# A change to a kernel

A Trainium2 kernel in raw Bass. Each change is traced through the code before it is run; then its result is given, and at the end why.

## The inputs

From the reference program:

~~~python
kernel_name = 'mk_xattn_seq_d2_seqx_r8_e36e69'
~~~

The reference program's inputs, by name, type and shape:

~~~text
x: float32 [64, 128, 128]
ctx_1024: float32 [64, 77, 128]
mask_Bx1xSxS2_fk0: float32 [64, 1, 128, 77]
L0_xattn_Wq: float32 [128, 128]
L0_xattn_bq: float32 [128]
L0_xattn_Wk: float32 [128, 128]
L0_xattn_bk: float32 [128]
L0_xattn_Wv: float32 [128, 128]
L0_xattn_bv: float32 [128]
L0_xattn_Wo: float32 [128, 128]
L0_xattn_bo: float32 [128]
L0_xattn_gamma: float32 [128]
L0_xattn_beta: float32 [128]
L1_xattn_attn_norm_w: float32 [128]
L1_xattn_to_qkv_w: float32 [128, 3072]
L1_xattn_to_out_w: float32 [1024, 128]
L1_xattn_persist_mem: float32 [16, 16, 64]
L1_xattn_mem_pool_norm_w: float32 [128]
L1_xattn_to_mem_tokens_w: float32 [128, 128]
L1_xattn_ff_norm_w: float32 [128]
L1_xattn_ff_w1: float32 [128, 682]
L1_xattn_ff_b1: float32 [682]
L1_xattn_ff_w2: float32 [341, 128]
L1_xattn_ff_b2: float32 [128]
~~~

## The kernel

This version passes the check below. Parts that the changes do not touch are left out, as marked.

~~~python
from contextlib import ExitStack
from functools import partial
import numpy as np
import concourse.bass as bass
from concourse import mybir
ALU = mybir.AluOpType
ACT = mybir.ActivationFunctionType
F32 = mybir.dt.float32
BF16 = mybir.dt.bfloat16
F32R = mybir.dt.float32r
AX_X = mybir.AxisListType.X
B, S, D = 64, 128, 128
S2 = 77
H = 16
HD0 = D // H
GROUP = 4
DH = 64
INNER = H * DH
PAIRS = H // 2
SEG = 64
NSEG = S // SEG
NPM, NM = 16, 16
PRE = 1 + NPM
KEYS = SEG + PRE
VW = DH + 1
DFF = 341
FCH = 3
FROWS = [128, 128, DFF - 256]
LN_EPS, RMS_EPS = 1e-5, 1.1920929e-07
CLAMP = 50.0
BANK = 512
NEG = -1e30
CHUNKS = 4
QK = ("q0", "k0", "q1", "k1")
def banks(ctx, nc, psum, stage, first_bank, n_banks, tasks, same_bank=()):
    names = [t[0] for t in tasks]
    steps_on = [n > 0 and name not in same_bank for n, name in enumerate(names)]
    place = [sum(steps_on[:n + 1]) % n_banks for n in range(len(names))]
    fills = [ctx.enter_context(nc.semaphore(f"{stage}_bank{first_bank + n}_filled")) for n in range(n_banks)]
    def in_bank_of(task):
        n = names.index(task)
        users = [m for m in range(len(names)) if place[m] == place[n]]
        return users, users.index(n)
    def at(task):
        return psum[:, first_bank + place[names.index(task)], :]
    def fill(task):
        return fills[place[names.index(task)]]
    def is_filled(task, seq):
        users, position = in_bank_of(task)
        return fill(task), seq * len(users) + (position + 1)
    def is_free(task, seq):
        users, position = in_bank_of(task)
        _, read, k, per_seq = tasks[users[position - 1]]
        if position > 0:
            return read, seq * per_seq + k
        return read, 0 if first(seq) else seq * per_seq + (k - per_seq)
    return at, fill, is_filled, is_free
def steps(semaphore, *names):
    return semaphore, lambda name, seq: seq * len(names) + (names.index(name) + 1)
def wait(eng, signal_count):
    signal, count = signal_count
    if not (isinstance(count, int) and count <= 0):
        eng.wait_ge(signal, count)
def passed(eng, signal):
    eng.sem_inc(signal, 1)
def first(seq):
    return isinstance(seq, int) and seq == 0
def build(nc, x, ctx_in, mask, cross_pack, cols_pack, rows_pack, to_qkv_w, to_out_w, persist_mem, to_mem_tokens_w, ff_w1, ff_w2,
          c_rope, c_tables, c_select, out):
    with ExitStack() as ctx:
        def sb(name, shape, dt=F32):
            return ctx.enter_context(nc.sbuf_tensor(name, shape, dt))
        def sem(name):
            return ctx.enter_context(nc.semaphore(name))
        psum = ctx.enter_context(nc.psum_tensor("psum", [128, 8, BANK], F32))
        memv_dram = nc.dram_tensor("memv_dram", (B, INNER), F32, kind="Internal").ap()
        cross_w = sb("cross_w", [128, 5 * D + 2 * GROUP])
        wq, wk, wv, wo, ident = (cross_w[:, D * n:D * (n + 1)] for n in range(5))
        wqkv = sb("wqkv", [D, 3 * INNER])
        wqkv_hi, wqkv_lo = (sb(n, [D, 3 * INNER], F32R) for n in ("wqkv_hi", "wqkv_lo"))
# ... lines 81 to 85 left out
        BQ, BK, BV, NW, PW, FW = range(6)
# ... lines 87 to 89 left out
        bo_rep, ga_rep, be_rep, b2_rep = (rows[:, n, :] for n in range(4))
        ident_b = sb("ident_b", [128, 128], BF16)
        rope = sb("rope", [128, 2, DH])
        headmask = cross_w[:, 5 * D:].rearrange("p (a b) -> p a b", a=2)
        head_bias = sb("head_bias", [128, 2, GROUP])
        causal_b = sb("causal_b", [128, SEG], BF16)
        select_b = sb("select_b", [128, H * NSEG, KEYS], BF16)
        stack_b = sb("stack_b", [128, SEG], BF16)
        shift_b = sb("shift_b", [128, SEG], BF16)
        x_sb = sb("x_sb", [S, D])
        ctx_sb = sb("ctx_sb", [S2, D])
        mask_sb = sb("mask_sb", [S, S2])
        xT = sb("xT", [D, S])
        ctxT = sb("ctxT", [D, S2])
        wT = sb("wT", [S2, S])
        xb = sb("xb", [S, D])
        q0T = sb("q0T", [D, S])
        k0T = sb("k0T", [D, S2])
        q0T_hi, k0T_hi = sb("q0T_hi", [D, S], F32R), sb("k0T_hi", [D, S2], F32R)
        q0T_rest, k0T_rest = sb("q0T_rest", [D, S]), sb("k0T_rest", [D, S2])
        qmask_hi, qmask_lo = (sb(n, [D, GROUP, S], F32R) for n in ("qmask_hi", "qmask_lo"))
        kmask_hi, kmask_lo = (sb(n, [D, GROUP, S2], F32R) for n in ("kmask_hi", "kmask_lo"))
        VB = 4 * HD0 + 40
        v0 = sb("v0", [S2, 4, 4, VB])
        z0 = sb("z0", [S2, H, S])
        rden0 = sb("rden0", [128, 2, S])
        c0T = sb("c0T", [D, S])
# ... lines 117 to 148 left out
        HALF = (S2 + 1) // 2
# ... lines 150 to 152 left out
        stage2 = sb("stage2", [128, 3 * SEG])
        table_in = sb("table_in", [1, 1])
        nhalf = sb("nhalf", [128, 1])
        pm_sb = sb("pm_sb", [NPM, INNER])
        pool_n = sb("pool_n", [B, 3, D])
        pool_st = sb("pool_st", [B, 4])
        pool_nT = sb("pool_nT", [D, B])
        memT = sb("memT", [D, B])
        memv = sb("memv", [B, INNER])
        cross_w_in = sem("cross_w_in")
        w_in = sem("w_in")
        ctx_all_in = [sem(f"ctx_all{k}_in") for k in range(CHUNKS)]
        ctx_sums_step = sem("ctx_sums_step")
        wqkv_in = sem("wqkv_in")
        pm_v_in = sem("pm_v_in")
        zeros_step = sem("zeros_step")
        zeros_set = sem("zeros_set")
        wqkv_hi_ready = sem("wqkv_hi_ready")
        wqkv_lo_ready = sem("wqkv_lo_ready")
        consts_cast = sem("consts_cast")
        setup_pe, setup_act, setup_dve, setup_pool = sem("setup_pe"), sem("setup_act"), sem("setup_dve"), sem("setup_pool")
        memv_stored = sem("memv_stored")
        dve_passed, pool_passed, sp_passed = sem("dve_passed"), sem("pool_passed"), sem("sp_passed")
        inputs_in = sem("inputs_in")
        inT_ready = sem("inT_ready")
        xb_ready = sem("xb_ready")
        qk0_ready = sem("qk0_ready")
        qkv0_ready = sem("qkv0_ready")
        rest0_step = sem("rest0_step")
        lo0_ready = sem("lo0_ready")
        z_ready = sem("z_ready")
        clip_ready = sem("clip_ready")
        exp0_ready = sem("exp0_ready")
        c0T_ready = sem("c0T_ready")
# ... lines 187 to 212 left out
        hnT_ready = sem("hnT_ready")
        x1b_ready = sem("x1b_ready")
        gate_ready = sem("gate_ready")
        sT_ready = sem("sT_ready")
        tanh_step = sem("tanh_step")
        silu_ready = sem("silu_ready")
        out_ready = sem("out_ready")
        out_stored = sem("out_stored")
        cross_at, cross_fill, cross_filled, cross_free = banks(ctx, nc, psum, "cross", 0, 2, [
            ("inT", inT_ready, 1, 1), ("qkv", qkv0_ready, 1, 1), *[(f"score{t}", z_ready, t + 1, 4) for t in range(4)],
            ("pv0", c0T_ready, 1, 2), ("pv1", c0T_ready, 2, 2), ("wo", r_ready, 1, 1)])
        self_at, self_fill, self_filled, self_free = banks(ctx, nc, psum, "self", 2, 4, [
            ("xnT", xnT_lo_ready, 1, 1), ("q0", rope_ready, 1, 4), ("k0", rope_ready, 2, 4), ("v0", v_ready, 1, 2),
            ("q1", rope_ready, 3, 4), ("k1", rope_ready, 4, 4),
            *[(f"{name}T", q_ready if name[0] == "q" else k_ready, int(name[1]) + 1, 2) for name in QK],
            ("v1", v_ready, 2, 2),
            *[(f"max{t}", max_ready, t + 1, 4) for t in range(4)],
            *[(f"score{t}", probs_ready, t + 1, 4) for t in range(3)],
            ("shift", shift_ready, 1, 1), ("score3", probs_ready, 4, 4),
            *[(f"pv{t}", o_ready, t + 1, 4) for t in range(4)]], same_bank=("score3",))
# ... lines 233 to 235 left out
        self_steps = steps(self_step, "hi", *[f"rden{t}" for t in range(4)])
        cross_loads = [(cross_w[:], cross_pack), (cols[:], cols_pack),
                       (rows[:].rearrange("p n d -> p (n d)"), rows_pack.rearrange("(a n) d -> a (n d)", a=1).broadcast_to([128, 4 * D]))]
        weight_loads = [
            (wmem[:], to_mem_tokens_w), (stage2[:], c_tables),
# ... lines 241 to 244 left out
        CROSS_WEIGHTS_IN, WEIGHTS_IN = 16 * len(cross_loads), 16 * len(weight_loads)
        chunk = [slice(HALF * k // CHUNKS, HALF * (k + 1) // CHUNKS) for k in range(CHUNKS)]
        def columns(name):
            lo = INNER * (name[0] == "k") + BANK * int(name[1])
            return slice(lo, lo + BANK)
        block = ctx.enter_context(nc.Block())
        def pipeline(eng, body, rest_of_setup):
            body(0, None, None)
            rest_of_setup()
            body(1, 0, None)
            body(2, 1, 0)
            with eng.Fori(1, B - 2) as i:
                body(i + 2, i + 1, i)
            body(None, B - 1, B - 2)
            body(None, None, B - 1)
        @block.sync
        def _(sp):
            for dst, src in cross_loads:
                sp.dma_start(dst, src).then_inc(cross_w_in, 16)
            def rest_of_setup():
                sp.dma_start(wqkv[:], to_qkv_w).then_inc(wqkv_in, 16)
                for k, tokens in enumerate(chunk):
                    for half in range(2):
                        n = min(tokens.stop, S2 - HALF * half) - tokens.start
                        lo = HALF * half + tokens.start
                        sp.dma_start(ctx_all[B * half:B * (half + 1), tokens.start:tokens.start + n, :],
                                     ctx_in[:, lo:lo + n, :]).then_inc(ctx_all_in[k], 16)
                for dst, src in weight_loads:
                    sp.dma_start(dst, src).then_inc(w_in, 16)
                sp.wait_ge(zeros_set, 3)
                for s in range(NSEG):
                    sp.dma_start(vall[s][SEG + 1:KEYS, 0:H * VW].rearrange("n (h w) -> n h w", h=H)[:, :, 0:DH],
                                 persist_mem.rearrange("h n d -> n h d")).then_inc(pm_v_in, 16)
            def store(f):
                sp.wait_ge(out_ready, f + 1)
                passed(sp, sp_passed)
                sp.dma_start(out[bass.ds(f, 1), :, :].rearrange("b s d -> (b s) d"), out_sb[:]).then_inc(out_stored, 16)
            def body(c, a, f):
                if c is not None:
                    if not first(c):
                        wait(sp, cross_filled("inT", c - 1))
                        passed(sp, sp_passed)
                    wait(sp, (xb_ready, c))
                    passed(sp, sp_passed)
                    sp.dma_start(x_sb[:], x[bass.ds(c, 1), :, :].rearrange("b s d -> (b s) d")).then_inc(inputs_in, 16)
                    sp.dma_start(ctx_sb[:], ctx_in[bass.ds(c, 1), :, :].rearrange("b s d -> (b s) d")).then_inc(inputs_in, 16)
                    sp.dma_start(mask_sb[:], mask[bass.ds(c, 1), :, :, :].rearrange("b u s k -> (b u s) k")).then_inc(inputs_in, 16)
                if a is not None:
                    if first(a):
                        sp.wait_ge(setup_act, 4)
                        sp.dma_start(memv_dram, memv[:]).then_inc(memv_stored, 16)
                        sp.wait_ge(memv_stored, 16)
                    else:
                        wait(sp, self_filled("pv3", a - 1))
                        passed(sp, sp_passed)
                    for s in range(NSEG):
                        sp.dma_start(vall[s][SEG:SEG + 1, 0:H * VW].rearrange("n (h w) -> n h w", h=H)[:, :, 0:DH],
                                     memv_dram[bass.ds(a, 1), :].rearrange("b (h d) -> b h d", h=H)).then_inc(memv_in, 16)
                if f is not None and not first(f):
                    store(f - 1)
            pipeline(sp, body, rest_of_setup)
            store(B - 1)
            sp.wait_ge(out_stored, 16 * B)
        @block.gpsimd
        def _(pool):
            nc.gpsimd.memset(nhalf[:], -0.5)
            for t in (v0, *vall, qpad, mt, half_gate, tanh_gate):
                nc.gpsimd.memset(t[:], 0.0).then_inc(zeros_step, 1)
            pool.wait_ge(zeros_step, 7)
            nc.gpsimd.memset(v0[:, :, :, 4 * HD0:5 * HD0], 1.0).then_inc(zeros_set, 1)
            for s in range(NSEG):
                nc.gpsimd.memset(vall[s][:, 0:H * VW].rearrange("n (h w) -> n h w", h=H)[:, :, DH:VW], 1.0).then_inc(zeros_step, 1)
            pool.wait_ge(zeros_step, 9)
            for s in range(NSEG):
                mem_col = vall[s][SEG:SEG + 1, 0:H * VW].rearrange("n (h w) -> n h w", h=H)[:, :, DH:VW]
                nc.gpsimd.memset(mem_col, float(NM)).then_inc(zeros_set, 1)
            pool.wait_ge(setup_dve, 1)
            def rest_of_setup():
                pass
            def body(c, a, f):
                def rotated(name):
                    pool.wait_ge(rope_ready, a * 4 + (QK.index(name) + 1))
                    sl = columns(name)
                    nc.gpsimd.tensor_tensor(ra[:, sl], ra[:, sl], rb[:, sl], ALU.add).then_inc(rot_ready, 1)
                def lower(which):
                    rest, lo, width = ((q0T_rest, qmask_lo, S), (k0T_rest, kmask_lo, S2))[which]
                    return nc.gpsimd.tensor_tensor(lo[:], headmask[:, which, :].unsqueeze(2).broadcast_to([D, GROUP, width]),
                                                   rest[:].unsqueeze(1).broadcast_to([D, GROUP, width]), ALU.mult)
                if c is not None:
                    pool.wait_ge(qk0_ready, c + 1)
                    nc.gpsimd.tensor_tensor(q0T_rest[:], q0T[:], q0T_hi[:].bitcast(F32), ALU.subtract)
                    nc.gpsimd.tensor_tensor(k0T_rest[:], k0T[:], k0T_hi[:].bitcast(F32), ALU.subtract).then_inc(rest0_step, 1)
                    pool.wait_ge(rest0_step, c + 1)
                    lower(1)
                if f is not None:
                    pool.wait_ge(ms1_ready, f + 1)
                    nc.gpsimd.tensor_tensor(st1[:, 2:3], st1[:, 0:1], nhalf[:], ALU.pow).then_inc(rms1_ready, 1)
                if c is not None:
                    lower(0).then_inc(lo0_ready, 1)
                if a is not None:
                    if first(a):
                        pool.wait_ge(setup_dve, 4)
                        nc.gpsimd.tensor_tensor(pool_st[:, 1:2], pool_st[:, 0:1], nhalf[0:B, :], ALU.pow).then_inc(setup_pool, 1)
                    for name in QK:
                        rotated(name)
                if a is not None:
                    if first(a):
                        pool.wait_ge(setup_act, 3)
                    else:
                        wait(pool, self_filled("score3", a - 1))
                    mk = memk[:, bass.ds(a, 1), :].rearrange("p b c -> p c b").unsqueeze(2).broadcast_to([128, PAIRS, NSEG, 1])
                    nc.gpsimd.tensor_copy(kall[:, :, :, SEG:SEG + 1], mk).then_inc(memk_ready, 1)
                if f is not None:
                    pool.wait_ge(gate_ready, f + 1)
                    wait(pool, (sT_ready, f))
                    nc.gpsimd.tensor_tensor(ug[:], tanh_gate[:], half_gate[:], ALU.mult).then_inc(tanh_step, 1)
                    pool.wait_ge(tanh_step, f + 1)
                    nc.gpsimd.tensor_tensor(ug[:], ug[:], half_gate[:], ALU.add).then_inc(silu_ready, 1)
                if c is not None:
                    pool.wait_ge(inputs_in, c * 48 + 48)
                    wait(pool, (xn_ready, c))
                    nc.gpsimd.tensor_tensor(xb[:], x_sb[:], bo_rep[:], ALU.add).then_inc(xb_ready, 1)
                    if first(c):
                        pool.wait_ge(wqkv_hi_ready, 1)
                        nc.gpsimd.tensor_tensor(wqkv_lo[:], wqkv[:], wqkv_hi[:].bitcast(F32), ALU.subtract).then_inc(wqkv_lo_ready, 1)
                if a is not None:
                    pool.wait_ge(xn_ready, a + 1)
                    wait(pool, (x1_ready, a))
                    passed(pool, pool_passed)
                    nc.gpsimd.tensor_scalar(y_keep[:], y[:], 1.0, 0.0, ALU.mult, ALU.add).then_inc(ykeep_ready, 1)
                if f is not None:
                    pool.wait_ge(x1_ready, f + 1)
                    wait(pool, (out_ready, f))
                    nc.gpsimd.tensor_tensor(x1b[:], x1[:], b2_rep[:], ALU.add).then_inc(x1b_ready, 1)
                if c is not None:
                    pool.wait_ge(var0_ready, c + 1)
                    nc.gpsimd.tensor_tensor(st0[:, 3:4], st0[:, 2:3], nhalf[:], ALU.pow).then_inc(rstd0_ready, 1)
                    pool.wait_ge(ms0_ready, c + 1)
                    nc.gpsimd.tensor_tensor(st0[:, 6:7], st0[:, 4:5], nhalf[:], ALU.pow).then_inc(rms0_ready, 1)
            pipeline(pool, body, rest_of_setup)
        @block.scalar
        def _(act):
            copy = lambda out, in_, **k: nc.scalar.activation(out, in_, ACT.Copy, **k)
            bank = lambda n: psum[:, n, :]
            act.wait_ge(zeros_step, 1)
            nc.scalar.activation(table_in[:], v0[0:1, 0, 0, 0:1], ACT.Exp)
            act.wait_ge(cross_w_in, CROSS_WEIGHTS_IN)
            act.wait_ge(setup_dve, 1)
            act.wait_ge(zeros_set, 3)
            def rest_of_setup():
                act.wait_ge(w_in, WEIGHTS_IN)
                for n in range(FCH):
                    nc.scalar.mul(half_bg[0:FROWS[n], n:n + 1], ff_bias[0:FROWS[n], 1, n:n + 1], 0.5)
            def memory_tokens():
                act.wait_ge(setup_pe, 3)
                copy(pool_nT[:], bank(6)[:, 0:B], scale=cols[:, PW:PW + 1]).then_inc(setup_act, 1)
                act.wait_ge(setup_pe, 4)
                copy(memT[:], bank(7)[:, 0:B]).then_inc(setup_act, 1)
                act.wait_ge(setup_pe, 5)
                copy(memk[:].rearrange("p b c -> p c b"), bank(6).rearrange("p (c b) -> p c b", c=PAIRS))
                copy(memv[:, 0:BANK], bank(7)[0:B, :], scale=float(NM)).then_inc(setup_act, 1)
                act.wait_ge(setup_pe, 6)
                copy(memv[:, BANK:2 * BANK], bank(6)[0:B, :], scale=float(NM))
                pk = bank(7)[:, 0:PAIRS * NPM].rearrange("p (c n) -> p c n", c=PAIRS)
                for s in range(NSEG):
                    last = copy(kall[:, :, s, SEG + 1:KEYS], pk)
                last.then_inc(setup_act, 1)
            def body(c, a, f):
                def values(t):
                    wait(act, self_filled(f"v{t}", a))
                    for s in range(NSEG):
                        dst = vall[s][0:SEG, VW * 8 * t:VW * 8 * (t + 1)].rearrange("n (h w) -> n h w", h=8)[:, :, 0:DH]
                        last = copy(dst, self_at(f"v{t}")[SEG * s:SEG * (s + 1), :].rearrange("n (h d) -> n h d", h=8))
                    last.then_inc(v_ready, 1)
                def turned(t):
                    wait(act, self_filled(f"q{t}T", a))
                    for h in range(2):
                        rows = slice(DH * h, DH * (h + 1))
                        last = copy(qpad[rows, 4 * t:4 * t + 4, :, h, :],
                                    self_at(f"q{t}T")[rows, :].rearrange("p (c s i) -> p c s i", c=4, s=NSEG))
                    last.then_inc(q_ready, 1)
                def heads(t):
                    wait(act, ff_filled(f"oT{t}", f))
                    copy(oT[:, 4 * t:4 * t + 4, :].rearrange("p c s -> p (c s)"), ff_at(f"oT{t}")).then_inc(oT_ready, 1)
                def exp_cross(t):
                    act.wait_ge(clip_ready, c * 4 + (t + 1))
                    zt = z0[:, 4 * t:4 * t + 4, :]
                    nc.scalar.activation(zt, zt, ACT.Exp, scale=float(HD0) ** -0.5).then_inc(exp0_ready, 1)
                if c is not None:
                    wait(act, cross_filled("inT", c))
                    wait(act, (z_ready, c * 4))
                    p = cross_at("inT")
                    copy(xT[:], p[:, 0:S])
                    copy(ctxT[:], p[:, S:S + S2])
                    copy(wT[:], p[0:S2, 256:256 + S], scale=0.5, bias=0.5).then_inc(inT_ready, 1)
                if a is not None:
                    wait(act, self_filled("xnT", a))
                    copy(xnT_hi[:], self_at("xnT")[:, 0:S], scale=cols[:, NW:NW + 1]).then_inc(xnT_hi_ready, 1)
                if f is not None:
                    heads(0)
                    heads(1)
                if c is not None:
                    wait(act, cross_filled("qkv", c))
                    p = cross_at("qkv")
                    for dst in (q0T, q0T_hi):
                        nc.scalar.activation(dst[:], p[:, 0:S], ACT.Identity, bias=cols[:, BQ:BQ + 1])
                    for dst in (k0T, k0T_hi):
                        last = nc.scalar.activation(dst[:], p[:, S:S + S2], ACT.Identity, bias=cols[:, BK:BK + 1])
                    last.then_inc(qk0_ready, 1)
                    for r in range(GROUP):
                        nc.scalar.activation(qmask_hi[:, r, :], p[:, 0:S], ACT.Identity,
                                             scale=headmask[:, 0, r:r + 1], bias=head_bias[:, 0, r:r + 1])
                    for g in range(GROUP):
                        nc.scalar.activation(kmask_hi[:, g, :], p[:, S:S + S2], ACT.Identity,
                                             scale=headmask[:, 1, g:g + 1], bias=head_bias[:, 1, g:g + 1])
                    copy(v0[:, :, :, 0:HD0], p[0:S2, 256:384].rearrange("k (g r d) -> k g r d", g=4, r=4)).then_inc(qkv0_ready, 1)
                if f is not None:
                    wait(act, ff_filled("hnT", f))
                    copy(hnT[:], ff_at("hnT")[:, 0:S], scale=cols[:, FW:FW + 1]).then_inc(hnT_ready, 1)
                if c is not None and first(c):
                    act.wait_ge(wqkv_in, 16)
                    copy(wqkv_hi[:], wqkv[:]).then_inc(wqkv_hi_ready, 1)
                if a is not None:
                    if first(a):
                        memory_tokens()
                    values(0)
                if f is not None:
                    wait(act, ff_filled("gate", f))
                    for n in range(FCH):
                        m = FROWS[n]
                        for dst, function in ((tanh_gate, ACT.Tanh), (half_gate, ACT.Identity)):
                            last = nc.scalar.activation(dst[0:m, n, :], ff_at("gate")[0:m, S * n:S * (n + 1)], function,
                                                        scale=0.5, bias=half_bg[0:m, n:n + 1])
                    last.then_inc(gate_ready, 1)
                if a is not None:
# ... lines 480 to 484 left out
                if a is not None:
                    turned(1)
                    values(1)
                    wait(act, self_filled("shift", a))
                    copy(shift_b[0:64, :], self_at("shift")[0:64, 0:SEG]).then_inc(shift_ready, 1)
                    for t in range(4):
                        wait(act, self_filled(f"score{t}", a))
                        nc.scalar.activation(probs[:, 2 * t:2 * t + 2, :, :, :].rearrange("k c s h i -> k (c s h i)"),
                                             self_at(f"score{t}")[0:KEYS, :], ACT.Exp, scale=float(DH) ** -0.5).then_inc(probs_ready, 1)
            pipeline(act, body, rest_of_setup)
        @block.vector
        def _(dve):
            V = nc.vector
            def then(ins, steps_of, name, seq):
                semaphore, done = steps_of
                ins.then_inc(semaphore, 1)
                wait(dve, (semaphore, done(name, seq)))
# ... lines 502 to 506 left out
            dve.wait_ge(zeros_set, 3)
            V.memset(ctx_all[B:2 * B, S2 - HALF:HALF, :], 0.0).then_inc(ctx_sums_step, 1)
            dve.wait_ge(ctx_sums_step, 1)
            def sum_tokens(k):
                dve.wait_ge(ctx_all_in[k], 32)
                V.reduce_sum(ctx_sums[:, k, :], ctx_all[:, chunk[k], :].rearrange("p s d -> p d s"), AX_X).then_inc(ctx_sums_step, 1)
            sum_tokens(0)
            sum_tokens(1)
            def rest_of_setup():
                sum_tokens(3)
                dve.wait_ge(ctx_sums_step, CHUNKS + 1)
                V.reduce_sum(ctx_sums[:, CHUNKS, :], ctx_sums[:, 0:CHUNKS, :].rearrange("p s d -> p d s"), AX_X).then_inc(setup_dve, 1)
                dve.wait_ge(w_in, WEIGHTS_IN)
            def context_means():
                dve.wait_ge(setup_pe, 2)
                V.tensor_scalar(pool_n[:, 0, :], psum[0:B, 7, 0:D], 1.0 / S2, None, ALU.mult).then_inc(setup_dve, 1)
                dve.wait_ge(setup_dve, 3)
                V.tensor_tensor_reduce(out=pool_n[:, 1, :], in0=pool_n[:, 0, :], in1=pool_n[:, 0, :], scale=1.0 / D, scalar=RMS_EPS,
                                       op0=ALU.mult, op1=ALU.add, accum_out=pool_st[:, 0:1]).then_inc(setup_dve, 1)
            def normalised_means():
                dve.wait_ge(setup_pool, 1)
                V.tensor_scalar(pool_n[:, 2, :], pool_n[:, 0, :], pool_st[:, 1:2], None, ALU.mult).then_inc(setup_dve, 1)
            def cast_tables():
                V.tensor_copy(ident_b[:], ident[:])
                V.tensor_copy(causal_b[:], stage2[:, 0:SEG])
                V.tensor_copy(stack_b[:], stage2[:, SEG:2 * SEG])
                V.tensor_copy(shift_b[:], stage2[:, 2 * SEG:3 * SEG])
                V.tensor_copy(select_b[:].rearrange("p n k -> p (n k)"), stage[:]).then_inc(consts_cast, 1)
            def body(c, a, f):
                def rotary(name):
                    wait(dve, self_filled(name, a))
                    sl = columns(name)
                    p = self_at(name).rearrange("n (h d) -> n h d", h=8)
                    V.tensor_tensor(ra[:, sl].rearrange("n (h d) -> n h d", h=8), p,
                                    rope[:, 0, :].unsqueeze(1).broadcast_to([S, 8, DH]), ALU.mult)
                    p = self_at(name).rearrange("n (h e t) -> n h e t", h=8, t=2)[:, :, :, ::-1]
                    V.tensor_tensor(rb[:, sl].rearrange("n (h e t) -> n h e t", h=8, t=2), p,
                                    rope[:, 1, :].rearrange("n (e t) -> n e t", t=2).unsqueeze(1).broadcast_to([S, 8, DH // 2, 2]),
                                    ALU.mult).then_inc(rope_ready, 1)
                def masked(t):
                    wait(dve, cross_filled(f"score{t}", c))
                    V.tensor_tensor(z0[:, 4 * t:4 * t + 4, :], cross_at(f"score{t}")[0:S2, :].rearrange("k (h q) -> k h q", h=4),
                                    wT[:].unsqueeze(1).broadcast_to([S2, 4, S]), ALU.mult).then_inc(z_ready, 1)
                def clamped(t):
                    lim = CLAMP * float(HD0) ** 0.5
                    zt = z0[:, 4 * t:4 * t + 4, :]
                    dve.wait_ge(z_ready, c * 4 + (t + 1))
                    passed(dve, dve_passed)
                    V.tensor_scalar(zt, zt, lim, -lim, ALU.min, ALU.max).then_inc(clip_ready, 1)
                def context_sums(t):
                    wait(dve, cross_filled(f"pv{t}", c))
                    V.reciprocal(rden0[:, t, :], cross_at(f"pv{t}")[:, 0:S]).then_inc(cross_step, 1)
                def context(t):
                    wait(dve, (cross_step, cross_steps[1](f"rden{t}", c)))
                    for half in (0, 64):
                        row = 64 * t + half // 2
                        last = V.tensor_tensor(c0T[row:row + 32, :], cross_at(f"pv{t}")[half:half + 32, 0:S],
                                               rden0[half + 32:half + 64, t, :], ALU.mult)
                    last.then_inc(c0T_ready, 1)
                def normalised(t):
                    wait(dve, self_filled(f"pv{t}", a))
                    p = self_at(f"pv{t}")[:, 0:4 * VW].rearrange("n (h w) -> n h w", h=4)
                    then(V.reciprocal(rden1[:, 4 * t:4 * t + 4].unsqueeze(2), p[:, :, DH:VW]), self_steps, f"rden{t}", a)
                    V.tensor_tensor(o[:, 4 * t:4 * t + 4, :], p[:, :, 0:DH],
                                    rden1[:, 4 * t:4 * t + 4].unsqueeze(2).broadcast_to([S, 4, DH]), ALU.mult).then_inc(o_ready, 1)
# ... lines 572 to 578 left out
                if f is not None:
# ... lines 580 to 583 left out
                    dve.wait_ge(x1_ready, f + 1)
                    V.tensor_tensor_reduce(out=x1sq[:], in0=x1[:], in1=x1[:], scale=1.0 / D, scalar=RMS_EPS, op0=ALU.mult, op1=ALU.add,
                                           accum_out=st1[:, 0:1]).then_inc(ms1_ready, 1)
                if a is not None:
# ... lines 588 to 592 left out
                        wait(dve, ff_filled("hnT", f - 1))
                    dve.wait_ge(rms1_ready, f + 1)
                    V.tensor_scalar(hn[:], x1[:], st1[:, 2:3], None, ALU.mult).then_inc(hn_ready, 1)
                if a is not None:
                    rotary("q1")
                    rotary("k1")
                    if first(a):
                        cast_tables()
                if c is not None:
                    dve.wait_ge(inT_ready, c + 1)
                    masked(0)
                    masked(1)
                    clamped(0)
                    clamped(1)
                    masked(2)
                    masked(3)
                    clamped(2)
                    clamped(3)
                    if first(c):
# ... lines 612 to 647 left out
                if c is not None:
                    wait(dve, cross_filled("wo", c))
                    dve.wait_ge(xb_ready, c + 1)
                    V.tensor_tensor(r0[:], cross_at("wo")[:, 0:D], xb[:], ALU.add).then_inc(r_ready, 1)
                    dve.wait_ge(r_ready, c + 1)
                    then(V.bn_stats(bn0[:], r0[:]), cross_steps, "bn", c)
# ... lines 654 to 684 left out
        def _(pe):
# ... lines 686 to 689 left out
            def rest_of_setup():
                pe.wait_ge(w_in, WEIGHTS_IN)
                pe.wait_ge(wqkv_lo_ready, 1)
            def context_means():
                pe.wait_ge(setup_dve, 2)
                mm(bank(7)[0:B, 0:D], stage2[:, SEG:2 * SEG], ctx_sums[:, CHUNKS, :]).then_inc(setup_pe, 1)
            def memory_tokens():
                pe.wait_ge(setup_dve, 5)
                nc.tensor.transpose(bank(6)[:, 0:B], pool_n[:, 2, :], ident[0:B, 0:B]).then_inc(setup_pe, 1)
                pe.wait_ge(setup_act, 1)
                mm(bank(7)[:, 0:B], wmem[:], pool_nT[:]).then_inc(setup_pe, 1)
# ... lines 701 to 712 left out
            def body(c, a, f):
                def project(name):
                    lo = INNER * "qkv".index(name[0]) + BANK * int(name[1])
                    wait(pe, self_free(name, a))
                    w = slice(lo, lo + BANK)
                    mm(self_at(name), xnT_hi[:], wqkv_hi[:, w], stop=False)
                    mm(self_at(name), xnT_hi[:], wqkv_lo[:, w], start=False, stop=False)
                    mm(self_at(name), xnT_lo[:], wqkv_hi[:, w], start=False).then_inc(self_fill(name), 1)
                def cross_scores(t):
                    wait(pe, cross_free(f"score{t}", c))
                    out = cross_at(f"score{t}")[0:S2, :]
                    q_hi, q_lo = (m[:].rearrange("p r i -> p (r i)") for m in (qmask_hi, qmask_lo))
                    mm(out, kmask_hi[:, t, :], q_hi, stop=False)
                    mm(out, kmask_hi[:, t, :], q_lo, start=False, stop=False)
                    mm(out, kmask_lo[:, t, :], q_hi, start=False).then_inc(cross_fill(f"score{t}"), 1)
                def weigh_cross(t):
                    wait(pe, cross_free(f"pv{t}", c))
                    pe.wait_ge(exp0_ready, c * 4 + (2 * t + 2))
                    for r in range(4):
                        for g in (2 * t, 2 * t + 1):
                            half, lo = 64 * (g % 2), 4 * VB * g + 64 * r
                            last = mm(cross_at(f"pv{t}")[half:half + 64, 0:S], v0_flat[:, lo:lo + 64],
                                      z0[:, 4 * g + r, :], start=r == 0, stop=r == 3)
                    last.then_inc(cross_fill(f"pv{t}"), 1)
                def turn(name):
                    wait(pe, self_free(f"{name}T", a))
                    pe.wait_ge(rot_ready, a * 4 + (QK.index(name) + 1))
                    lo = columns(name).start
                    for n in range(4):
                        last = nc.tensor.transpose(self_at(f"{name}T")[:, 128 * n:128 * (n + 1)],
                                                   ra[:, lo + 128 * n:lo + 128 * (n + 1)], ident[:])
                    last.then_inc(self_fill(f"{name}T"), 1)
                def scores(t):
                    wait(pe, self_free(f"score{t}", a))
                    for n in range(4):
                        pair, s = 2 * t + n // 2, n % 2
                        mm(self_at(f"score{t}")[0:KEYS, 128 * n:128 * (n + 1)], kall[:, pair, s, :],
                           qpad[:, pair, s, :, :].rearrange("p h i -> p (h i)"), start=n == 0, stop=False)
                def less_maxima(t):
                    for n in range(4):
                        pair, s = 2 * t + n // 2, n % 2
                        p = self_at(f"score{t}")[0:KEYS, 128 * n:128 * (n + 1)]
                        for h in range(2):
                            last = mm(p[:, SEG * h:SEG * (h + 1)], select_b[:, (2 * pair + h) * NSEG + s, :], shift_b[:], start=False)
                    last.then_inc(self_fill(f"score{t}"), 1)
                def weigh(t):
                    for n in range(4):
                        pair, h = 2 * t + n // 2, n % 2
                        for s in range(NSEG):
                            w = VW * (4 * t + n)
                            last = mm(self_at(f"pv{t}")[SEG * s:SEG * (s + 1), VW * n:VW * (n + 1)],
                                      probs[:, pair, s, h, :], vall[s][:, w:w + VW])
                    last.then_inc(self_fill(f"pv{t}"), 1)
                def turn_heads(t):
                    wait(pe, ff_free(f"oT{t}", f))
                    for n in range(4):
                        pair = 4 * t + n
                        if n % 2 == 0:
                            pe.wait_ge(o_ready, f * 4 + (pair // 2 + 1))
                        last = nc.tensor.transpose(ff_at(f"oT{t}")[:, 128 * n:128 * (n + 1)],
                                                   o[:, 2 * pair:2 * pair + 2, :].rearrange("n h d -> n (h d)"), ident[:])
                    last.then_inc(ff_fill(f"oT{t}"), 1)
                if c is not None:
                    wait(pe, cross_free("inT", c))
                    pe.wait_ge(inputs_in, c * 48 + 48)
                    p = cross_at("inT")
                    nc.tensor.transpose(p[:, 0:S], x_sb[:], ident[:])
                    nc.tensor.transpose(p[:, S:S + S2], ctx_sb[:], ident[0:S2, 0:S2])
                    nc.tensor.transpose(p[0:S2, 256:256 + S], mask_sb[:], ident[:]).then_inc(cross_fill("inT"), 1)
                if f is not None:
                    turn_heads(0)
                if a is not None:
                    wait(pe, self_free("xnT", a))
                    pe.wait_ge(xn_ready, a + 1)
                    nc.tensor.transpose(self_at("xnT")[:, 0:S], xn[:], ident[:]).then_inc(self_fill("xnT"), 1)
                if f is not None:
                    turn_heads(1)
                if c is not None:
                    wait(pe, cross_free("qkv", c))
                    pe.wait_ge(inT_ready, c + 1)
                    p = cross_at("qkv")
                    mm(p[:, 0:S], wq[:], xT[:])
                    mm(p[:, S:S + S2], wk[:], ctxT[:])
                    mm(p[0:S2, 256:256 + D], ctxT[:], wv[:]).then_inc(cross_fill("qkv"), 1)
                if a is not None:
                    pe.wait_ge(xnT_lo_ready, a + 1)
                    project("q0")
                    if first(a):
                        context_means()
                if f is not None:
                    wait(pe, ff_free("out", f))
                    for n in range(PAIRS):
                        if n % 4 == 0:
                            pe.wait_ge(oT_ready, f * 2 + (n // 4 + 1))
                        last = mm(ff_at("out")[:, 0:D], oT[:, n, :], wout[:, n, :], start=n == 0, stop=n == PAIRS - 1)
                    last.then_inc(ff_fill("out"), 1)
                if a is not None:
                    project("k0")
                    project("q1")
                    project("k1")
                    project("v0")
                    if first(a):
                        memory_tokens()
                if f is not None:
                    wait(pe, ff_free("hnT", f))
                    pe.wait_ge(hn_ready, f + 1)
                    nc.tensor.transpose(ff_at("hnT")[:, 0:S], hn[:], ident[:]).then_inc(ff_fill("hnT"), 1)
                if c is not None:
                    pe.wait_ge(qkv0_ready, c + 1)
                    pe.wait_ge(lo0_ready, c + 1)
                    cross_scores(0)
# ... lines 824 to 871 left out
                if c is not None:
                    pe.wait_ge(c0T_ready, c * 2 + 2)
                    mm(cross_at("wo")[:, 0:D], c0T[:], wo[:]).then_inc(cross_fill("wo"), 1)
                if a is not None:
                    for t in range(4):
# ... lines 877 to 898 left out
def constants():
# ... lines 900 to 907 left out
    causal = np.tile(np.where(i[None, :] > i[:, None], NEG, 0.0), (2, 1)).astype(f)
    stack = np.tile(np.eye(SEG), (2, 1)).astype(f)
# ... lines 910 to 915 left out
    for j in range(SEG):
        select[64 + j, :, :, j] = 1.0
    return {"ident": np.eye(128, dtype=f), "headmask": headmask, "rope": rope,
            "tables": np.concatenate([causal, stack, shift], 1), "select": select.reshape(128, -1)}
def layout(inputs):
    f = np.float32
    l0 = lambda *names: [inputs[f"L0_xattn_{n}"] for n in names]
    l1 = lambda *names: [inputs[f"L1_xattn_{n}"] for n in names]
    table = constants()
    ff_b1 = np.zeros((128, 2, FCH), f)
    for part, half in enumerate(np.split(l1("ff_b1")[0], 2)):
        for c in range(FCH):
            ff_b1[0:FROWS[c], part, c] = half[128 * c:128 * c + FROWS[c]]
    columns = l0("bq", "bk", "bv") + l1("attn_norm_w", "mem_pool_norm_w", "ff_norm_w")
    return [inputs["x"], inputs["ctx_1024"], inputs["mask_Bx1xSxS2_fk0"],
            np.concatenate(l0("Wq", "Wk", "Wv", "Wo") + [table["ident"], table["headmask"]], 1),
            np.concatenate([np.stack(columns, 1), ff_b1.reshape(128, -1)], 1),
            np.stack(l0("bo", "gamma", "beta") + l1("ff_b2")),
            *l1("to_qkv_w", "to_out_w", "persist_mem", "to_mem_tokens_w", "ff_w1", "ff_w2"),
            table["rope"], table["tables"], table["select"]]
def kernel(**inputs):
    import concourse.bacc as bacc
    from concourse.bass_utils import run_bass_kernel_spmd
    nc = bacc.Bacc("TRN2", target_bir_lowering=False, num_devices=1)
    arrays, args = {}, []
    for n, value in enumerate(layout(inputs)):
        value = np.ascontiguousarray(value)
        arrays[f"in_{n}"] = value
        args.append(nc.dram_tensor(f"in_{n}", value.shape, mybir.dt.from_np(value.dtype), kind="ExternalInput").ap())
    out = nc.dram_tensor("out", (B, S, D), F32, kind="ExternalOutput").ap()
    build(nc, *args, out)
    return run_bass_kernel_spmd(nc, [arrays], core_ids=[0]).results[0]["out"]
~~~

## The check

Each version is built for the chip and then run in the instruction-level simulator with its race detector on. The run must end, and the outputs must be finite and agree with the reference within bounds. A version can fail by a data race, a semaphore race, a deadlock, NaN or inf, wrong values, a read of memory that it has not written, or a refusal by the build. The simulator fills memory that was never written with NaN and refuses most reads of bytes that still belong to an earlier tile.

## Change 1, to the kernel above

~~~diff
--- before.py
+++ after.py
@@ -65,7 +65,7 @@
     eng.sem_inc(signal, 1)
 def first(seq):
     return isinstance(seq, int) and seq == 0
-def build(nc, x, ctx_in, mask, cross_pack, cols_pack, rows_pack, to_qkv_w, to_out_w, persist_mem, to_mem_tokens_w, ff_w1, ff_w2,
+def build(nc, seq_pack, mask_t, ctx_in, cross_pack, cols_pack, rows_pack, to_qkv_w, to_out_w, persist_mem, to_mem_tokens_w, ff_w1, ff_w2,
           c_rope, c_tables, c_select, out):
     with ExitStack() as ctx:
         def sb(name, shape, dt=F32):
@@ -96,11 +96,9 @@
         select_b = sb("select_b", [128, H * NSEG, KEYS], BF16)
         stack_b = sb("stack_b", [128, SEG], BF16)
         shift_b = sb("shift_b", [128, SEG], BF16)
-        x_sb = sb("x_sb", [S, D])
-        ctx_sb = sb("ctx_sb", [S2, D])
-        mask_sb = sb("mask_sb", [S, S2])
-        xT = sb("xT", [D, S])
-        ctxT = sb("ctxT", [D, S2])
+        seq_in = sb("seq_in", [128, S + S2 + D])
+        xT, ctxT, x_sb = seq_in[:, 0:S], seq_in[:, S:S + S2], seq_in[:, S + S2:]
+        maskT = sb("maskT", [S2, S])
         wT = sb("wT", [S2, S])
         xb = sb("xb", [S, D])
         q0T = sb("q0T", [D, S])
@@ -174,7 +172,7 @@
         memv_stored = sem("memv_stored")
         dve_passed, pool_passed, sp_passed = sem("dve_passed"), sem("pool_passed"), sem("sp_passed")
         inputs_in = sem("inputs_in")
-        inT_ready = sem("inT_ready")
+        wT_ready = sem("wT_ready")
         xb_ready = sem("xb_ready")
         qk0_ready = sem("qk0_ready")
         qkv0_ready = sem("qkv0_ready")
@@ -219,7 +217,7 @@
         out_ready = sem("out_ready")
         out_stored = sem("out_stored")
         cross_at, cross_fill, cross_filled, cross_free = banks(ctx, nc, psum, "cross", 0, 2, [
-            ("inT", inT_ready, 1, 1), ("qkv", qkv0_ready, 1, 1), *[(f"score{t}", z_ready, t + 1, 4) for t in range(4)],
+            ("qkv", qkv0_ready, 1, 1), *[(f"score{t}", z_ready, t + 1, 4) for t in range(4)],
             ("pv0", c0T_ready, 1, 2), ("pv1", c0T_ready, 2, 2), ("wo", r_ready, 1, 1)])
         self_at, self_fill, self_filled, self_free = banks(ctx, nc, psum, "self", 2, 4, [
             ("xnT", xnT_lo_ready, 1, 1), ("q0", rope_ready, 1, 4), ("k0", rope_ready, 2, 4), ("v0", v_ready, 1, 2),
@@ -282,13 +280,14 @@
             def body(c, a, f):
                 if c is not None:
                     if not first(c):
-                        wait(sp, cross_filled("inT", c - 1))
+                        wait(sp, cross_filled("qkv", c - 1))
                         passed(sp, sp_passed)
                     wait(sp, (xb_ready, c))
                     passed(sp, sp_passed)
-                    sp.dma_start(x_sb[:], x[bass.ds(c, 1), :, :].rearrange("b s d -> (b s) d")).then_inc(inputs_in, 16)
-                    sp.dma_start(ctx_sb[:], ctx_in[bass.ds(c, 1), :, :].rearrange("b s d -> (b s) d")).then_inc(inputs_in, 16)
-                    sp.dma_start(mask_sb[:], mask[bass.ds(c, 1), :, :, :].rearrange("b u s k -> (b u s) k")).then_inc(inputs_in, 16)
+                    wait(sp, (wT_ready, c))
+                    passed(sp, sp_passed)
+                    sp.dma_start(seq_in[:], seq_pack[bass.ds(c, 1), :, :].rearrange("b p n -> (b p) n")).then_inc(inputs_in, 16)
+                    sp.dma_start(maskT[:], mask_t[bass.ds(c, 1), :, :].rearrange("b k s -> (b k) s")).then_inc(inputs_in, 16)
                 if a is not None:
                     if first(a):
                         sp.wait_ge(setup_act, 4)
@@ -361,7 +360,7 @@
                     pool.wait_ge(tanh_step, f + 1)
                     nc.gpsimd.tensor_tensor(ug[:], ug[:], half_gate[:], ALU.add).then_inc(silu_ready, 1)
                 if c is not None:
-                    pool.wait_ge(inputs_in, c * 48 + 48)
+                    pool.wait_ge(inputs_in, c * 32 + 32)
                     wait(pool, (xn_ready, c))
                     nc.gpsimd.tensor_tensor(xb[:], x_sb[:], bo_rep[:], ALU.add).then_inc(xb_ready, 1)
                     if first(c):
@@ -430,13 +429,6 @@
                     act.wait_ge(clip_ready, c * 4 + (t + 1))
                     zt = z0[:, 4 * t:4 * t + 4, :]
                     nc.scalar.activation(zt, zt, ACT.Exp, scale=float(HD0) ** -0.5).then_inc(exp0_ready, 1)
-                if c is not None:
-                    wait(act, cross_filled("inT", c))
-                    wait(act, (z_ready, c * 4))
-                    p = cross_at("inT")
-                    copy(xT[:], p[:, 0:S])
-                    copy(ctxT[:], p[:, S:S + S2])
-                    copy(wT[:], p[0:S2, 256:256 + S], scale=0.5, bias=0.5).then_inc(inT_ready, 1)
                 if a is not None:
                     wait(act, self_filled("xnT", a))
                     copy(xnT_hi[:], self_at("xnT")[:, 0:S], scale=cols[:, NW:NW + 1]).then_inc(xnT_hi_ready, 1)
@@ -461,6 +453,10 @@
                 if f is not None:
                     wait(act, ff_filled("hnT", f))
                     copy(hnT[:], ff_at("hnT")[:, 0:S], scale=cols[:, FW:FW + 1]).then_inc(hnT_ready, 1)
+                if c is not None:
+                    act.wait_ge(inputs_in, c * 32 + 32)
+                    wait(act, (z_ready, c * 4))
+                    copy(wT[:], maskT[:], scale=0.5, bias=0.5).then_inc(wT_ready, 1)
                 if c is not None and first(c):
                     act.wait_ge(wqkv_in, 16)
                     copy(wqkv_hi[:], wqkv[:]).then_inc(wqkv_hi_ready, 1)
@@ -599,7 +595,7 @@
                     if first(a):
                         cast_tables()
                 if c is not None:
-                    dve.wait_ge(inT_ready, c + 1)
+                    dve.wait_ge(wT_ready, c + 1)
                     masked(0)
                     masked(1)
                     clamped(0)
@@ -772,28 +768,21 @@
                         last = nc.tensor.transpose(ff_at(f"oT{t}")[:, 128 * n:128 * (n + 1)],
                                                    o[:, 2 * pair:2 * pair + 2, :].rearrange("n h d -> n (h d)"), ident[:])
                     last.then_inc(ff_fill(f"oT{t}"), 1)
-                if c is not None:
-                    wait(pe, cross_free("inT", c))
-                    pe.wait_ge(inputs_in, c * 48 + 48)
-                    p = cross_at("inT")
-                    nc.tensor.transpose(p[:, 0:S], x_sb[:], ident[:])
-                    nc.tensor.transpose(p[:, S:S + S2], ctx_sb[:], ident[0:S2, 0:S2])
-                    nc.tensor.transpose(p[0:S2, 256:256 + S], mask_sb[:], ident[:]).then_inc(cross_fill("inT"), 1)
                 if f is not None:
                     turn_heads(0)
                 if a is not None:
                     wait(pe, self_free("xnT", a))
                     pe.wait_ge(xn_ready, a + 1)
                     nc.tensor.transpose(self_at("xnT")[:, 0:S], xn[:], ident[:]).then_inc(self_fill("xnT"), 1)
-                if f is not None:
-                    turn_heads(1)
                 if c is not None:
                     wait(pe, cross_free("qkv", c))
-                    pe.wait_ge(inT_ready, c + 1)
+                    pe.wait_ge(inputs_in, c * 32 + 32)
                     p = cross_at("qkv")
                     mm(p[:, 0:S], wq[:], xT[:])
                     mm(p[:, S:S + S2], wk[:], ctxT[:])
                     mm(p[0:S2, 256:256 + D], ctxT[:], wv[:]).then_inc(cross_fill("qkv"), 1)
+                if f is not None:
+                    turn_heads(1)
                 if a is not None:
                     pe.wait_ge(xnT_lo_ready, a + 1)
                     project("q0")
@@ -927,7 +916,9 @@
         for c in range(FCH):
             ff_b1[0:FROWS[c], part, c] = half[128 * c:128 * c + FROWS[c]]
     columns = l0("bq", "bk", "bv") + l1("attn_norm_w", "mem_pool_norm_w", "ff_norm_w")
-    return [inputs["x"], inputs["ctx_1024"], inputs["mask_Bx1xSxS2_fk0"],
+    x, ctx_in = inputs["x"], inputs["ctx_1024"]
+    seq_pack = np.concatenate([x.transpose(0, 2, 1), ctx_in.transpose(0, 2, 1), x], 2)
+    return [seq_pack, inputs["mask_Bx1xSxS2_fk0"][:, 0].transpose(0, 2, 1), ctx_in,
             np.concatenate(l0("Wq", "Wk", "Wv", "Wo") + [table["ident"], table["headmask"]], 1),
             np.concatenate([np.stack(columns, 1), ff_b1.reshape(128, -1)], 1),
             np.stack(l0("bo", "gamma", "beta") + l1("ff_b2")),
~~~

### Trace

**Step 1. The hunks in order.**
1. `build` takes `seq_pack, mask_t, ctx_in` in place of `x, ctx_in, mask`.
2. One tile `seq_in` [128, 333] holds the views `xT`, `ctxT`, `x_sb`. `maskT` [77, 128] is new; `ctx_sb` and `mask_sb` go.
3. `inT_ready` becomes `wT_ready`.
4. Task "inT" leaves the cross list; eight tasks remain on banks 0 and 1.
5. SP waits on `cross_filled("qkv", c - 1)`, `xb_ready`, `wT_ready`, then issues two loads on `inputs_in`.
6. Pool waits for `c * 32 + 32`.
7. ACT loses the three inT copies and two waits.
8. ACT gains `copy(wT[:], maskT[:], ...)` after the hnT copy.
9. DVE waits on `wT_ready`.
10. PE loses three transposes; qkv waits on `inputs_in` and moves ahead of `turn_heads(1)`.
11. `layout` packs and transposes on the host.

**Step 2. Shapes and order of arguments.** x is [64,128,128] and the context [64,77,128]. Transposed they are [64,128,128] and [64,128,77]; with x the last axis is 128+77+128 = 333 = `S + S2 + D`. Columns 0:128 are xT, 128:205 ctxT, 205:333 x, as the views cut them. The mask [64,1,128,77] becomes [64,77,128], the shape of `maskT`. The list order is `seq_pack`, mask, `ctx_in`, the order of the signature, and `kernel` makes each contiguous. `ctxT` starts at byte 512 and `x_sb` at byte 820, both multiples of 4, which is the fp32 start rule of the Trainium skill, "SBUF — State Buffer". SBUF falls from 460 to 333+128 = 461 words against the old 128+128+77+128+77 = 538, so it shrinks. The figure 460 is a slip; 461 against 538 stands.

**Step 3. Bank places.** `place` alternates: qkv 0, score0 1, score1 0, score2 1, score3 0, pv0 1, pv1 0, wo 1. Bank 0 holds qkv, score1, score3, pv1; bank 1 holds score0, score2, pv0, wo. `cross_filled("qkv", c)` is 4c+1 on bank 0: 1, 5, 253 for c = 0, 1, 63. `cross_free("qkv", c)` looks at `users[-1]` = pv1: `c0T_ready >= 2c + (2-2)` = 2c, the last read of pv1 in c-1; it is skipped for c = 0. `cross_free("score0", c)` looks at wo: `r_ready >= c`. score1 needs `qkv0_ready >= c+1`, score2 and score3 need `z_ready` 4c+1 and 4c+2, pv0 and pv1 need 4c+3 and 4c+4. Each names the last reader of the tenant before it.

**Step 4. The wo matmul.** It has no `cross_free` wait, only `pe.wait_ge(c0T_ready, c * 2 + 2)`. Is its bank still being read? Its predecessor is now pv0, freed at 2c+1. The wait for 2c+2 lies past that, and `context(0)` waits for the pv0 reciprocal through `cross_step` before its own increment. Bank 1 is clear.

**Step 5. Overwriting `seq_in` and `maskT`.** Readers of load c-1: three PE matmuls (`xT`, `ctxT`), the Pool add (`x_sb`), the ACT copy (`maskT`). SP waits for bank 0's fill at 4(c-1)+1, carried by the third matmul; the Trainium skill, "PSUM — Partial Sum Buffer", states that matmuls complete in program order, so all three are done. `xb_ready >= c` rides on the Pool add, `wT_ready >= c` on the ACT copy. For c = 1 the values are 1, 1, 1; for c = 63 they are 249, 63, 63. Every reader is covered.

**Step 6. Counts on `inputs_in`.** Two DMAs of 16 give 32 per sequence: targets 32, 64, 96, and 2048 at c = 63. The skill's DMA rule warns that later DMAs on a shared semaphore can fill an earlier count. Can load c+1 be in flight while a waiter stands at 32c+32? The waiters are PE, Pool and ACT. Load c+1 is issued only after qkv(c) fills, `xb_ready >= c+1` and `wT_ready >= c+1`, each produced behind that engine's wait. All three waits have passed before the next increment, and 32c+32 needs both loads complete. The new `wait(sp, (wT_ready, c))` is what orders the ACT waiter.

**Step 7. `wT` and `wT_ready`.** The writer waits `z_ready >= 4c`, the fourth `masked` of c-1, the last reader of `wT`. DVE reads after `wT_ready >= c+1`. Can increment c+2 overtake a waiter at c+1? It needs `z_ready >= 4c+4`, behind the DVE wait, and `inputs_in >= 32c+64`, behind the SP wait. Neither can be overtaken. `maskT` is written by the DMA before its first read, ordered by `act.wait_ge(inputs_in, ...)`. The copy is SBUF to SBUF in fp32 on 77 partitions from partition 0, legal for ScalarE. Its neighbours touch `hnT`, `wqkv_hi` and other tiles, not `wT` or `maskT`.

**Step 8. Waits lost with the removed blocks.** PE lost `cross_free("inT", c)`, which was `c0T_ready`-side or `r_ready`-side depending on its bank, and `inT_ready >= c+1`, which implied `z_ready >= 4c` and ACT progress. The old list put inT, score0, score2, pv0, wo on bank 0, so the lost wait was `r_ready >= c`; score0 now carries it. ACT lost `z_ready >= 4c` ahead of its qkv copies, which overwrite `qmask_hi`, `kmask_hi`, `v0`, `q0T`, `k0T`. They still wait for qkv(c) filled, which follows `c0T_ready >= 2c` and, in PE order, all score and pv matmuls of c-1. Those score matmuls waited `lo0_ready >= c`, which follows Pool's reads of `q0T`, `k0T` through `rest0_step`. The overwrites stay ordered.

**Step 9. Weights at c = 0.** PE formerly reached `wq` behind `inT_ready`, whose producer had waited `act.wait_ge(cross_w_in, CROSS_WEIGHTS_IN)`. The PE preamble, lines 686 to 689, is left out. The removed transposes read `ident`, a slice of the same `cross_w`, as PE's first body instructions with only `inputs_in` printed before them. So an order from the `cross_w` load to PE's body start existed, and it covers `wq`, `wk`, `wv` in that tile. The printed lines show no new gap.

**Step 10. Cycles.** SP load c+1 needs qkv(c), `xb`(c), `wT`(c), all from trip c. qkv(c) needs load c and pv1(c-1) read. The `wT` copy needs load c and `z_ready` of c-1. ACT reaches it after `heads(1)`, the qkv copies and hnT. PE issues qkv, then `turn_heads(1)`; qkv needs nothing from ACT's trip c, so `heads(1)` is fed. hnT needs DVE's `hn`, written before `dve.wait_ge(wT_ready, c + 1)`. PE's `cross_scores(0)` follows hnT. ACT work that needs the masked scores comes after the `wT` copy in the printed order; parts of the bodies are left out. With c = None nothing waits on these names. No cycle appears.

**Step 11. Weighing.** Values are unchanged: the host transposes are exact and `wT` is still 0.5·mask+0.5. Bank handovers, counts and overwrites each close on a printed wait. The riskiest new access is the DMA into `seq_in` and `maskT` over three engines' reads, closed by the three SP waits, with `wait(sp, (wT_ready, c))` the deciding new one. The forecast is a pass.

Verdict before the run: it passes the check (chance of passing: 85 in 100).

### Result

The version failed with a data race.

~~~text
RaceCondition: Single-core race (core 0)
WRITE(v0) without proper synchronization with prior op READ(v0) which is Activation instruction #1, but this WRITE is only synchronized with Activation instructions through #0.
Prior Instruction I-377 : ACT Activation wait:S[zeros_step]>=1 out=[dt.float32@table_in_set:[[1, 1], [1, 1]]] in=[dt.float32@v0_set:[[1152, 1], [1, 1]], 0, 1, 0] func=ActivationFunctionType.Exp 
Current Instruction I-394 : ACT Activation out=[dt.float32@v0_set:[[1152, 77], [72, 16], [1, 8]]] in=[dt.float32@psum_set+256:[[4096, 77], [1, 128]], 0, 1, 0] func=ActivationFunctionType.Copy  update:S[qkv0_ready]++1
~~~

## Trying a fix

The message sets Activation #1, the table-warming `nc.scalar.activation(table_in[:], v0[0:1, 0, 0, 0:1], ACT.Exp)` (I-377), against the `qkv0_ready` copy into `v0[:, :, :, 0:HD0]` (I-394). Element 0 belongs to both, and the writer is ordered after Activation #0 only. Before the change, ACT's first body group incremented `inT_ready`; PE waited for it before the qkv matmuls, whose fill ACT awaited, so the Exp was known to be finished. Change 1 moved PE to `inputs_in` and `wT_ready` behind the qkv copies, so at c = 0 nothing carries ACT's progress back to ACT. Step 8 looked only at handovers from c-1. A repair that keeps the Exp needs an order for that read or an input that nobody rewrites. `nhalf`, set by the Pool memset in front of `v0`'s, supplies the latter without restoring the removed chain.

~~~diff
--- before.py
+++ after.py
@@ -387,5 +387,5 @@
             bank = lambda n: psum[:, n, :]
             act.wait_ge(zeros_step, 1)
-            nc.scalar.activation(table_in[:], v0[0:1, 0, 0, 0:1], ACT.Exp)
+            nc.scalar.activation(table_in[:], nhalf[0:1, :], ACT.Exp)
             act.wait_ge(cross_w_in, CROSS_WEIGHTS_IN)
             act.wait_ge(setup_dve, 1)
~~~

The Exp no longer touches `v0`, and no printed line writes `nhalf` again, so the reported pair disappears. Its new input is written before the `v0` memset whose increment satisfies `zeros_step >= 1`; the result is finite, and no printed line reads `table_in`. No count or space changes. The risks are a second same-engine hazard once covered by `inT_ready`, perhaps in a left-out line, and an objection to a memset covered only by its successor's increment. A pass is likely. Chance of passing: 84 in 100.

The patched version passed the check.

The run confirms that the pair on `v0` was the only fault the check met, and that it accepts the `nhalf` memset as covered by `zeros_step >= 1`, raised by the memset behind it; the patched version was not run on a chip. The patch cures the fault by removing the shared element. It adds no wait and gives up no part of the change. The printed code shows no second place to mend.

## Why change 1 failed

The rule comes from the message: a write must be synchronized through the earlier read of the same bytes, and program order between two compute instructions of one engine, TensorE's matmuls apart, does not count.

On the printed code only the checker objects: no printed line reads `table_in`, so a changed operand alters no output. The Trainium skill, "PSUM — Partial Sum Buffer", also states that ScalarE's queue is strict FIFO, and twelve activations lie between the two.

The trace in hindsight. Step 8 went wrong. It named the lost wait `inT_ready >= c+1` as implying "ACT progress", listed `v0` among the overwritten tiles, and closed with "The overwrites stay ordered." Its argument assumed that at c = 0 nothing had read `v0`. Step 9 did visit c = 0, but only for the weights in `cross_w`; its closing sentence "The printed lines show no new gap" holds for those weights alone. Step 9 quoted one wait of the ACT preamble, but no step looked at what the preamble reads, although its Exp is a printed line.

Listing every printed reader of `v0` would have found it. Asking which ACT increment stands behind `cross_filled("qkv", 0)` would have found none, since for c = 0 the wait on `cross_free` is skipped and the wait on `inputs_in`, which replaced the one on `inT_ready`, carries nothing of ACT.

Step 11's claim that overwrites "each close on a printed wait" is false for that write. Apart from the 460 that step 2 itself withdraws, the counts of steps 2 to 6 hold on recount (461 against 538; 253, 249, 2048). The trace named no second fault, and the run of the patched version showed none.

To carry over. When a change removes a cross-engine handshake from the first stage of a raw Bass pipeline, check the first trip against the preamble: list the setup instructions that read a tile the body later overwrites, on the same engine included, and find the semaphore chain that still orders each one.
